# A change to a kernel

A Trainium2 kernel in raw Bass. Each change is traced through the code before it is run; then its result is given, and at the end why.

## The inputs

The reference program's inputs, by name, type and shape:

~~~text
L0_attn_u: float32 [2, 1024, 128]
L0_attn_in_proj_w: float32 [776, 128]
L0_attn_conv1d_w: float32 [512, 1, 7]
L0_attn_conv1d_b: float32 [512]
L0_attn_dt_bias: float32 [4]
L0_attn_A_log: float32 [4]
L0_attn_D_w: float32 [4, 256]
L0_attn_D_b: float32 [4]
L0_attn_rms_w: float32 [256]
L0_attn_outproj_w: float32 [128, 256]
L0_ffn_ln1_w: float32 [4, 128]
L0_ffn_ln2_w: float32 [4, 128]
L0_ffn_wq: float32 [4, 128, 1024]
L0_ffn_wk: float32 [4, 128, 256]
L0_ffn_wv: float32 [4, 128, 256]
L0_ffn_wo: float32 [4, 1024, 128]
L0_ffn_wr: float32 [4, 128, 8]
L0_ffn_wg: float32 [4, 8, 128, 256]
L0_ffn_wu: float32 [4, 8, 128, 256]
L0_ffn_wd: float32 [4, 8, 256, 128]
~~~

## The kernel

This version passes the check below. Parts that the changes do not touch are left out, as marked.

~~~python
from contextlib import ExitStack
import numpy as np
import concourse.bass as bass
from concourse import mybir
F32 = mybir.dt.float32
F32R = mybir.dt.float32r
BF16 = mybir.dt.bfloat16
U32 = mybir.dt.uint32
ALU = mybir.AluOpType
ACT = mybir.ActivationFunctionType
AX = mybir.AxisListType
P = 128
BATCH, SEQ, DM = 2, 1024, 128
TOK = BATCH * SEQ
NT = TOK // P
TB = SEQ // P
CW = 512
NC4 = TOK // CW
SH, SP, SN = 4, 64, 64
DI = SH * SP
TAPS = 7
PAD = TAPS // 2
RMS_EPS = 1e-5
LAYERS, NH, NKV, HD, FF, NE = 4, 16, 4, 64, 256, 8
REP = NH // NKV
QW = REP * HD
WQKV = 2 * QW + 2 * P
WLAY = 2 + NE + NKV * HD
WEXP = 3 * FF
THETA, EPS = 10000.0, 1e-5
CLIP = 100.0
QT_ORDER = [3, 4, 2, 5, 1, 6, 0, 7]
UNITS = [(b, p, qt, hh) for b in range(BATCH) for p in range(REP // 2) for qt in QT_ORDER for hh in range(2)]
NU = len(UNITS)
NPAIR = NU // 2
CHUNKS = [(u, part) for u in range(NU) for part in range(2 if UNITS[u][2] >= 4 else 1)]
CHUNK_OF = {c: n for n, c in enumerate(CHUNKS)}
NCH = len(CHUNKS)
LAG_N, LAG_T, LAG_PV = 1, 3, 3
R_PROB, R_PT = 5, 4
ROPES = SEQ // CW * 3
PARTS = 2 * ROPES
SIDE = {s: ("b1", k) for k, s in enumerate([1, 3, 5] + list(range(11, 29, 2)))}
SIDE |= {33 + 2 * k: ("b0", k) for k in range(PARTS)}
SIDE |= {57: ("wo", 0), 59: ("wo", 1), 7: ("wo", 2), 9: ("wo", 3)}
SPLIT = 29
LAG_HI, LAG_LO = 2, 3
HEAD = 12
SPLIT_1, SPLIT_0 = 4, 12
def chunk(u, part):
    n = CHUNK_OF.get((u % NU, part))
    return None if n is None else u // NU * NCH + n
def last_chunk(u):
    return chunk(u, 1) or chunk(u, 0)
def buffer_before(u):
    r = u % NU
    if r >= R_PROB:
        return u - R_PROB
    return u - r - 1 - (NU - 1 - r) % R_PROB if u >= NU else None
def side(s, last):
    if s < 0 or s % NU not in SIDE:
        return None
    kind, k = SIDE[s % NU]
    owner = s // NU - (kind == "wo" and k >= 2)
    if owner < 0 or last and (owner == 1 or kind == "b0"):
        return None
    return kind, k, owner
def side_before(s, last):
    while s > 0:
        s -= 1
        if side(s, last):
            return side(s, last)
    return None
ARENA = 20480
GU = NC4 * 2
ITER_GU, ITER_Y = 2 * GU, 2 * NC4
def build(nc, u_tok, u_feat, w_in, conv_w, w_scan_out, rope, w_attn, w_o, w_layer, w_expert, out):
    with ExitStack() as ctx:
        def sb(name, shape, dt=F32):
            return ctx.enter_context(nc.sbuf_tensor(name, shape, dt))
        def sem(name):
            return ctx.enter_context(nc.semaphore(name))
        x = sb("x", [P, NT, DM])
        x1 = sb("x1", [P, NT, DM])
        hT = sb("hT", [P, TOK])
        cos_t = sb("cos_t", [P, SEQ])
        sin_t = sb("sin_t", [P, SEQ])
        wqkv = sb("wqkv", [P, WQKV])
        wqk_hi = sb("wqk_hi", [P, WQKV], F32R)
        wqk_lo = sb("wqk_lo", [P, WQKV], F32R)
        h_hi = sb("h_hi", [P, TOK], F32R)
        h_lo = sb("h_lo", [P, TOK], F32R)
        wo = sb("wo", [P, 2, DM])
        wlay = sb("wlay", [P, WLAY])
# ... lines 95 to 123 left out
        at = [0]
        def cut(*dims, new=False):
            if new:
                at[0] = 0
            n = int(np.prod(dims))
            v = arena[:, at[0]:at[0] + n]
            at[0] += n
            assert at[0] <= ARENA
            if len(dims) == 2:
                v = v.rearrange("p (a b) -> p a b", b=dims[1])
            if len(dims) == 3:
                v = v.rearrange("p (a b c) -> p a b c", b=dims[1], c=dims[2])
            return v
        ra = cut(2, CW, new=True)
        rb = cut(2, CW)
        v_all = cut(NT, NKV * HD)
# ... lines 140 to 147 left out
        SEQP = SEQ + 2 * PAD
# ... lines 149 to 165 left out
        def cut_x1(*dims):
            n = int(np.prod(dims))
            v = x1[:, :, :].rearrange("p t d -> p (t d)")[:, x1_at[0]:x1_at[0] + n]
            x1_at[0] += n
            assert x1_at[0] <= NT * DM
            return v.rearrange("p (a b) -> p a b", b=dims[1]) if len(dims) == 2 else v
# ... lines 172 to 193 left out
        ps_s = ctx.enter_context(nc.psum_tensor("ps_s", [P, 2, 2 * CW], F32))
        ps_t = ctx.enter_context(nc.psum_tensor("ps_t", [P, 2, CW], F32))
        ps_o = ctx.enter_context(nc.psum_tensor("ps_o", [P, 2, CW], F32))
        def bank(i):
            if i < 4:
                return ps_s[:, i // 2, (i % 2) * CW:(i % 2 + 1) * CW]
            return (ps_t if i < 6 else ps_o)[:, i % 2, :]
# ... lines 201 to 206 left out
        s_wl = sem("s_wl")
# ... lines 208 to 242 left out
        s_hh = sem("s_hh")
        s_hl = sem("s_hl")
        s_hn = sem("s_hn")
        s_nt = sem("s_nt")
        s_ht = sem("s_ht")
        s_vn = sem("s_vn")
        s_v = sem("s_v")
        s_ve = sem("s_ve")
        s_vg = sem("s_vg")
        s_qk = sem("s_qk")
        s_rc = sem("s_rc")
        s_rs = sem("s_rs")
        s_hi = sem("s_hi")
        s_lo = sem("s_lo")
        s_s = sem("s_s")
        s_m = sem("s_m")
        s_e = sem("s_e")
        s_r = sem("s_r")
# ... lines 261 to 269 left out
        s_alone = sem("s_alone")
# ... lines 271 to 277 left out
        s_ya = sem("s_ya")
        s_fin = sem("s_fin")
        block = ctx.enter_context(nc.Block())
        def scan_unit(v):
            c, b, d = v // 4, v // 2 % 2, v % 2
            return c, b, d, b * TB + (c if d == 0 else TB - 1 - c)
        NV = 4 * TB
        def c_cols(t, d):
            b, lo = t // TB, t % TB * P
            return c_pad[d * SN:(d + 1) * SN, b, lo + 2 * d:lo + 2 * d + P]
        @block.sync
        def _(sp):
            sp.dma_start(wsm[:, :], w_in).then_inc(s_in, 16)
            sp.dma_start(hT[:, :], u_feat).then_inc(s_in, 16)
            sp.dma_start(wqkv[:, 264:318], conv_w).then_inc(s_in, 16)
            sp.dma_start(wqkv[:, 0:264], w_scan_out).then_inc(s_in, 16)
            sp.dma_start(x[:, :, :], u_tok).then_inc(s_u, 16)
            sp.dma_start(cos_t[:, :], rope[0]).then_inc(s_u, 16)
            sp.dma_start(sin_t[:, :], rope[1]).then_inc(s_u, 16)
            sp.dma_start(wlay[:, :], w_layer[0]).then_inc(s_wl, 16)
            sp.dma_start(wo[:, :, :], w_o[0]).then_inc(s_wo, 16)
            for q in range(2):
                sp.dma_start(wexp[:, q, :], w_expert[q]).then_inc(s_we[q], 16)
            sp.wait_ge(s_x, 1)
            sp.dma_start(wqkv[:, :], w_attn[0]).then_inc(s_wa, 16)
            with sp.Fori(0, LAYERS) as layer:
                with sp.Fori(0, NKV) as g:
# ... lines 305 to 307 left out
                    sp.wait_ge(s_ow, it * NC4 + NC4)
                    sp.dma_start(wo[:, :, :], w_o[it + 1]).then_inc(s_wo, 16)
                sp.wait_ge(s_hh, (layer * 2 + 2) * NC4)
                sp.wait_ge(s_rt, layer + 1)
                sp.dma_start(wlay[:, :], w_layer[layer + 1]).then_inc(s_wl, 16)
                with sp.Fori(0, NE // 2) as e2:
                    it = layer * (NE // 2) + e2
# ... lines 315 to 322 left out
            sp.wait_ge(s_wo, 16 * (LAYERS * NKV + 1))
            sp.wait_ge(s_wl, 16 * (LAYERS + 1))
            for q in range(2):
                sp.wait_ge(s_we[q], 16 * (LAYERS * NE // 2 + 1))
        @block.gpsimd
        def _(pool):
            steps = [0]
            def fill(ap, value):
                steps[0] += 1
                pool.memset(ap, value).then_inc(s_cstep, 1)
                return steps[0]
            def keep(ap, pattern, base, ch, fill_value):
                pool.affine_select(out=ap, in_=ap, compare_op=ALU.is_ge, fill=fill_value, base=base,
                                   pattern=pattern, channel_multiplier=ch).then_inc(s_const, 1)
# ... lines 337 to 346 left out
            fill(c_pad[:, :, SEQ + 1:SEQ + 2], 0.0)
            pool.wait_ge(s_cstep, steps[0])
            for m in (ident, ident_b):
                pool.affine_select(out=m[:, :], in_=m[:, :], compare_op=ALU.not_equal, fill=1.0, base=0,
# ... lines 351 to 358 left out
            pool.iota(iota8[:, :], pattern=[[1, NE]], base=0, channel_multiplier=0,
                      allow_small_or_imprecise_dtypes=True).then_inc(s_const, 1)
            pool.wait_ge(s_coef, 1)
            pool.wait_ge(s_tre, NT)
            for t in range(NT):
                ins = pool.tensor_tensor(
# ... lines 365 to 367 left out
            ins.then_inc(s_yi, 1)
            pool.wait_ge(s_coef, 2)
            for v in range(NV):
                c, b, d, t = scan_unit(v)
                if v >= 2:
                    pool.wait_ge(s_eg, v - 1)
                pool.tensor_tensor(
                    a_u[:, v % 2], tri[:, 2 + d, :].unsqueeze(1).to_broadcast([P, SH, P]),
                    a_dt[:, t, d * SH:(d + 1) * SH].unsqueeze(2).to_broadcast([P, SH, P]), ALU.mult)\
                    .then_inc(s_au, 1)
                if v >= 2:
                    pool.wait_ge(s_y, v - 1)
                pool.tensor_tensor(
                    xw[:, v % 2, :].rearrange("p (h e) -> p h e", h=SH),
# ... lines 382 to 384 left out
            def root(n):
                pool.wait_ge(s_var, n)
                pool.tensor_tensor(rstd[:, :], var[:, :], neg_half[:, :], ALU.pow).then_inc(s_pow, 1)
            root(1)
            root(2)
            pool.wait_ge(s_x, 2)
            pool.tensor_copy(x1[:, :, :], x[:, :, :]).then_inc(s_x1, 1)
            with pool.Fori(0, LAYERS) as layer:
                root(layer * 2 + 3)
                def item(half, i):
                    pool.wait_ge(s_rc, half * PARTS + 2 * i + 2)
                    pool.tensor_tensor(ra[:, i % 2, :], ra[:, i % 2, :], rb[:, i % 2, :], ALU.add)\
                        .then_inc(s_rs, 1)
                def group_v(it, g, b):
                    half = slice(b * TB, (b + 1) * TB)
                    pool.sem_inc(s_alone, 1)
                    pool.tensor_copy(v_g[:, half, :], v_all[:, half, bass.ts(g, HD)]).then_inc(s_vg, 1)
                def group(it, g, last):
                    for i in range(ROPES):
                        item(it * 2 + 1, i)
                    pool.wait_ge(s_pv, it * NPAIR + 1)
                    group_v(it, g, 1)
                    if not last:
                        for i in range(ROPES):
                            item(it * 2 + 2, i)
                            if i == 2:
                                pool.wait_ge(s_pv, it * NPAIR + NPAIR // 2)
                                group_v(it, g + 1, 0)
                pool.wait_ge(s_ve, layer * (NT // 2) + NT // 2)
                group_v(layer * NKV, 0, 0)
                for i in range(ROPES):
                    item(layer * NKV * 2, i)
                with pool.Fori(0, NKV - 1) as g:
                    group(layer * NKV + g, g, False)
                group(layer * NKV + NKV - 1, NKV - 1, True)
                root(layer * 2 + 4)
            root(2 * LAYERS + 3)
        @block.scalar
        def _(act):
            for b in range(BATCH):
# ... lines 425 to 432 left out
                for j in range(4):
                    act.wait_ge(s_conv, b * 4 + j + 1)
                    dst = xbT[:, j, b * SEQ:(b + 1) * SEQ] if j < 3 else c_pad[:, b, 1:SEQ + 1]
                    act.activation(dst, dst, ACT.Silu).then_inc(s_silu, 1)
            for t in range(NT):
                act.wait_ge(s_tr, t + 1)
                act.activation(xb[:, t, :], bank(t % 4)[:, 0:DI + P], ACT.Copy).then_inc(s_tre, 1)
            act.activation(exp_a[:, :], hc[:, 8:16], ACT.Exp).then_inc(s_as, 1)
            act.wait_ge(s_vs, 3)
# ... lines 442 to 473 left out
            def norm_out(n, w):
                for c in range(NC4):
                    act.wait_ge(s_nt, n * NC4 + c + 1)
                    act.activation(hT[:, c * CW:(c + 1) * CW], bank(c), ACT.Copy, scale=wlay[:, w:w + 1])\
                        .then_inc(s_ht, 1)
                    act.activation(h_hi[:, c * CW:(c + 1) * CW], bank(c), ACT.Copy, scale=wlay[:, w:w + 1])\
                        .then_inc(s_hh, 1)
            def qk_high(it):
                act.wait_ge(s_wa, it * 16 + 16)
                act.activation(wqk_hi[:, :], wqkv[:, :], ACT.Copy).then_inc(s_qhi, 1)
            def expert_high(q, loads):
                act.wait_ge(s_we[q], loads * 16)
                act.activation(wg_hi[:, q, :], wexp[:, q, 0:2 * FF], ACT.Copy).then_inc(s_ghi, 1)
            qk_high(0)
            with act.Fori(0, LAYERS) as layer:
                act.wait_ge(s_wl, layer * 16 + 16)
                norm_out(layer * 2, 0)
                for i in range(NT // 2):
                    act.wait_ge(s_v, layer * (NT // 2) + i + 1)
                    act.activation(v_all[:, 2 * i:2 * i + 2, :],
                                   bank(4 + i % 4).rearrange("p (t n) -> p t n", t=2), ACT.Copy)\
                        .then_inc(s_ve, 1)
                def high(b, half, i):
                    c, what = i // 3, i % 3
                    cols = slice(b * SEQ + c * CW, b * SEQ + (c + 1) * CW)
                    act.wait_ge(s_rs, half * ROPES + i + 1)
                    if what == 0:
                        act.activation(k_hi[:, cols], ra[:, i % 2, :], ACT.Copy).then_inc(s_hi, 1)
                    else:
                        h = 2 * (what - 1)
                        act.activation(qs[0:HD, h, cols], ra[0:HD, i % 2, :], ACT.Copy, scale=HD ** -0.5)
                        act.activation(qs[HD:P, h + 1, cols], ra[HD:P, i % 2, :], ACT.Copy,
                                       scale=HD ** -0.5).then_inc(s_hi, 1)
                def steps(it, s0, s1, last=False):
                    for s in range(s0, s1):
                        j2 = s - 1 - LAG_T - LAG_PV
                        if j2 >= 0 and j2 % 2 == 0 and not (last and j2 >= NU):
                            j = j2 // 2
                            b, p, qt, _ = UNITS[j2 % NU]
                            col = (b * TB + qt) * P
                            act.wait_ge(s_pv, it * NPAIR + j + 1)
                            act.activation(o_t[:, p, col:col + P], ps_o[:, 0, j % 4 * P:(j % 4 + 1) * P],
                                           ACT.Copy).then_inc(s_oe, 1)
                        u = s - LAG_T
                        if u >= 0 and not (last and u >= NU):
                            for part in range(2 if chunk(u, 1) else 1):
                                n = chunk(u, part)
                                k0, k1 = part * 4, min(UNITS[u % NU][2] + 1, part * 4 + 4)
                                act.wait_ge(s_t, it * NCH + n + 1)
                                if u >= R_PT:
                                    act.wait_ge(s_pv, it * NPAIR + (u - R_PT) // 2 + 1)
                                act.activation(prob_t[:, u % R_PT, k0:k1, :],
                                               ps_t[:, n % 2, 0:(k1 - k0) * P].rearrange("p (k n) -> p k n", n=P),
                                               ACT.Copy).then_inc(s_ev, 1)
                        if not (last and s >= NU):
                            act.wait_ge(s_m, it * NU + s + 1)
                            if buffer_before(s) is not None:
                                act.wait_ge(s_t, it * NCH + last_chunk(buffer_before(s)) + 1)
                            u = s % NU
                            w = (UNITS[u][2] + 1) * P
                            act.activation(prob[:, u % R_PROB, 0:w], ps_s[:, s % 2, 0:w], ACT.Exp,
                                           bias=negmax[:, u:u + 1], accum_out=rowsum[:, u:u + 1])\
                                .then_inc(s_e, 1)
                        if s == SPLIT:
                            act.wait_ge(s_qk, (it * 2 + 2) * PARTS)
                            qk_high(it + 1)
                        got = side(s - LAG_HI, last)
                        if got and got[0] != "wo" and got[1] % 2 == 1:
                            kind, k, o = got
                            if kind == "b1":
                                high(1, (it + o) * 2 + 1, k // 2)
                            else:
                                high(0, (it + o) * 2 + 2, k // 2)
                for i in range(ROPES):
                    high(0, layer * NKV * 2, i)
                steps(layer * NKV, 0, HEAD)
                with act.Fori(0, NKV - 1) as g:
                    steps(layer * NKV + g, HEAD, NU + HEAD)
                steps(layer * NKV + NKV - 1, HEAD, NU + HEAD, last=True)
                act.wait_ge(s_s, (layer + 1) * NKV * NU)
                expert_high(0, layer * (NE // 2) + 1)
# ... lines 555 to 570 left out
        def _(dve):
            vs = [0]
            def step(ins):
                vs[0] += 1
                ins.then_inc(s_vs, 1)
                dve.wait_ge(s_vs, vs[0])
# ... lines 577 to 579 left out
            for b in range(BATCH):
                for j in range(4):
# ... lines 582 to 585 left out
                    for k in range(1, TAPS):
                        cstep[0] += 1
                        dve.wait_ge(s_vn, cstep[0])
                        ins = dve.scalar_tensor_tensor(out=dst, in0=proj[:, j, k:k + SEQ], scalar=cw[:, j, k:k + 1],
                                                       in1=dst, op0=ALU.mult, op1=ALU.add)
                        ins.then_inc(s_vn if k < TAPS - 1 else s_conv, 1)
            N_CONV = cstep[0]
            dve.wait_ge(s_dd, 1)
# ... lines 594 to 665 left out
            def squares(src, width, chain):
                for t in range(NT):
                    ins = dve.tensor_tensor_reduce(out=sq_for(width, t), in0=src[:, t, :], in1=src[:, t, :], scale=1.0,
                                                   scalar=0.0, op0=ALU.mult, op1=ALU.add,
                                                   accum_out=ssq[:, t:t + 1])
                chain(ins)
                dve.tensor_scalar(var[:, :], ssq[:, :], 1.0 / width, EPS, ALU.mult, ALU.add).then_inc(s_var, 1)
            def sq_for(width, t):
                return hn[:, t, :] if width == DM else flat[:, t * DI:(t + 1) * DI]
# ... lines 675 to 688 left out
            def moments(chain):
                for t in range(NT):
                    chain(dve.bn_stats(bn[:, t % 2, :], x[:, t, :]))
                    ins = dve.bn_aggr(mean_var[:, t, :], bn[:, t % 2, :])
                chain(ins)
                dve.tensor_scalar(var[:, :], mean_var[:, :, 1], EPS, None, ALU.add).then_inc(s_var, 1)
            moments(step)
            dve.wait_ge(s_pow, 2)
# ... lines 697 to 701 left out
            def qk_low(it):
                dve.wait_ge(s_qhi, it + 1)
                dve.tensor_tensor(wqk_lo[:, :], wqkv[:, :], wqk_hi[:, :].bitcast(F32), ALU.subtract)\
                    .then_inc(s_qlo, 1)
            def expert_low(q, n):
                dve.wait_ge(s_ghi, n)
                dve.tensor_tensor(wg_lo[:, q, :], wexp[:, q, 0:2 * FF], wg_hi[:, q, :].bitcast(F32), ALU.subtract)\
                    .then_inc(s_glo, 1)
            def h_low(n):
                for c in range(NC4):
                    cols = slice(c * CW, (c + 1) * CW)
                    dve.wait_ge(s_hh, n * NC4 + c + 1)
                    dve.tensor_tensor(h_lo[:, cols], hT[:, cols], h_hi[:, cols].bitcast(F32), ALU.subtract)\
                        .then_inc(s_hl, 1)
            qk_low(0)
            def norm(n, between=None):
                def chain(ins):
                    ins.then_inc(s_vn, 1)
                    dve.wait_ge(s_vn, N_CONV + n + 1)
                squares(x, DM, chain)
                if between:
                    between()
                dve.wait_ge(s_pow, n + 3)
                for t in range(NT):
                    ins = dve.tensor_scalar(hn[:, t, :], x[:, t, :], rstd[:, t:t + 1], None, ALU.mult)
                    if t % 4 == 3:
                        ins.then_inc(s_hn, 1)
            with dve.Fori(0, LAYERS) as layer:
                norm(layer * 2)
                h_low(layer * 2)
                def multiply(half, k, src):
                    i, c = k // 2, k // 6
                    dve.wait_ge(s_qk, half * PARTS + k + 1)
                    if i >= 2:
                        dve.wait_ge(s_lo, half * ROPES + i - 1)
                    dst, table = ((ra, cos_t), (rb, sin_t))[k % 2]
                    dve.tensor_tensor(dst[:, i % 2, :], src, table[:, c * CW:(c + 1) * CW], ALU.mult)\
                        .then_inc(s_rc, 1)
                def low(b, half, i):
                    c, what = i // 3, i % 3
                    cols = slice(b * SEQ + c * CW, b * SEQ + (c + 1) * CW)
                    dve.wait_ge(s_hi, half * ROPES + i + 1)
                    if what == 0:
                        dve.tensor_tensor(k_lo[:, cols], ra[:, i % 2, :], k_hi[:, cols].bitcast(F32),
                                          ALU.subtract).then_inc(s_lo, 1)
                    else:
                        h = 2 * (what - 1)
                        dve.scalar_tensor_tensor(
                            out=qs[HD:P, h, cols], in0=ra[0:HD, i % 2, :], scalar=HD ** -0.5,
                            in1=qs[0:HD, h, cols].bitcast(F32), op0=ALU.mult, op1=ALU.subtract)
                        dve.scalar_tensor_tensor(
                            out=qs[0:HD, h + 1, cols], in0=ra[HD:P, i % 2, :], scalar=HD ** -0.5,
                            in1=qs[HD:P, h + 1, cols].bitcast(F32), op0=ALU.mult, op1=ALU.subtract)\
                            .then_inc(s_lo, 1)
                def add_heads(it, c, src):
                    dve.wait_ge(s_ow, it * NC4 + c + 1)
                    dve.tensor_tensor(x[:, 4 * c:4 * c + 4, :], src.rearrange("p (t d) -> p t d", t=4),
                                      x[:, 4 * c:4 * c + 4, :], ALU.add).then_inc(s_xa, 1)
                def steps(it, s0, s1, last=False):
                    for s in range(s0, s1):
                        if not (last and s >= NU):
                            u = s % NU
                            w = (UNITS[u][2] + 1) * P
                            dve.wait_ge(s_s, it * NU + s + 1)
                            dve.tensor_reduce(negmax[:, u:u + 1], ps_s[:, s % 2, 0:w], AX.X, ALU.max,
                                              negate=True).then_inc(s_m, 1)
                        u = s - LAG_N
                        if u >= 0 and not (last and u >= NU):
                            dve.wait_ge(s_e, it * NU + u + 1)
                            c = u % NU
                            dve.reciprocal(rrow[:, c:c + 1], rowsum[:, c:c + 1]).then_inc(s_r, 1)
                            dve.wait_ge(s_r, it * NU + u + 1)
                            ap = prob[:, c % R_PROB, 0:(UNITS[c][2] + 1) * P]
                            dve.tensor_scalar(ap, ap, rrow[:, c:c + 1], None, ALU.mult).then_inc(s_p, 1)
                        got = side(s - 1, last)
                        if got:
                            kind, k, o = got
                            if kind == "wo":
                                add_heads(it + o, k, ps_o[:, 1, :])
                            else:
                                multiply((it + o) * 2 + (1 if kind == "b1" else 2), k, ps_o[:, 1, :])
                        got = side(s - LAG_LO, last)
                        if got and got[0] != "wo" and got[1] % 2 == 1:
                            kind, k, o = got
                            if kind == "b1":
                                low(1, (it + o) * 2 + 1, k // 2)
                            else:
                                low(0, (it + o) * 2 + 2, k // 2)
                        if s == SPLIT:
                            qk_low(it + 1)
                half = layer * NKV * 2
                for k in range(PARTS + 2):
                    if k < PARTS:
                        multiply(half, k, bank(k % 4))
                    if k >= 3 and k % 2 == 1:
                        low(0, half, k // 2 - 1)
                steps(layer * NKV, 0, HEAD)
                with dve.Fori(0, NKV - 1) as g:
                    steps(layer * NKV + g, HEAD, NU + HEAD)
                steps(layer * NKV + NKV - 1, HEAD, NU + HEAD, last=True)
                dve.wait_ge(s_xa, (layer + 1) * NKV * NC4)
                xf = x[:, :, :].rearrange("p t d -> p (t d)")
                rv = [0]
                def rstep(ins, alone=False):
                    rv[0] += 1
                    ins.then_inc(s_rv, 1)
                    dve.wait_ge(s_rv, layer * 14 + rv[0])
                    if alone:
                        dve.sem_inc(s_alone, 1)
# ... lines 811 to 814 left out
                dve.wait_ge(s_rt, layer + 1)
                dve.tensor_reduce(r1[:, :], logits, AX.X, ALU.max).then_inc(s_rmax, 1)
                dve.wait_ge(s_rmax, layer + 1)
                rstep(dve.tensor_tensor(pe_[:, :, :], logits, r1[:, :].unsqueeze(2).to_broadcast([P, NT, NE]),
# ... lines 819 to 883 left out
        def _(pe):
# ... lines 885 to 933 left out
            for v in range(NV + 1):
                if v < NV:
# ... lines 936 to 943 left out
                    pe.matmul(bank(2 + v % 2)[:, 0:P], xbT[rows, 2, t * P:(t + 1) * P], c_cols(t, d),
                              start=True, stop=True).then_inc(s_eg, 1)
                if v >= 1:
                    products(v - 1)
# ... lines 948 to 975 left out
            pe.wait_ge(s_x, 1)
            def split_product(dst, w_hi, w_lo, cols):
                pe.matmul(dst, w_hi, h_hi[:, cols], start=True, stop=False)
                pe.matmul(dst, w_hi, h_lo[:, cols], start=False, stop=False)
                return pe.matmul(dst, w_lo, h_hi[:, cols], start=False, stop=True)
            def norm_t(n):
                for c in range(NC4):
                    pe.wait_ge(s_hn, n * NC4 + c + 1)
                    for t4 in range(4):
                        ins = pe.transpose(bank(c)[:, t4 * P:(t4 + 1) * P], hn[:, 4 * c + t4, :], ident[:, :])
                    ins.then_inc(s_nt, 1)
            with pe.Fori(0, LAYERS) as layer:
                norm_t(layer * 2)
                pe.wait_ge(s_wl, layer * 16 + 16)
                for i in range(NT // 2):
                    pe.wait_ge(s_ht, layer * 2 * NC4 + i // 2 + 1)
                    if i >= 4:
                        pe.wait_ge(s_ve, layer * (NT // 2) + i - 3)
                    for k in range(2):
                        t = 2 * i + k
                        ins = pe.matmul(bank(4 + i % 4)[:, k * 256:(k + 1) * 256], hT[:, t * P:(t + 1) * P],
                                        wlay[:, 2 + NE:WLAY], start=True, stop=True)
                    ins.then_inc(s_v, 1)
                def part(k, b, dst):
                    i = k // 2
                    c, what = i // 3, i % 3
                    col = 2 * QW if what == 0 else (what - 1) * P
                    col += k % 2 * (P if what == 0 else QW)
                    split_product(dst, wqk_hi[:, col:col + P], wqk_lo[:, col:col + P],
                                  slice(b * SEQ + c * CW, b * SEQ + (c + 1) * CW)).then_inc(s_qk, 1)
                def heads_out(it, c, dst):
                    for t4 in range(4):
                        t = 4 * c + t4
                        for p in range(2):
                            ins = pe.matmul(dst[:, t4 * P:(t4 + 1) * P], o_t[:, p, t * P:(t + 1) * P],
                                            wo[:, p, :], start=(p == 0), stop=(p == 1))
                    ins.then_inc(s_ow, 1)
                def steps(it, s0, s1, last=False):
                    for s in range(s0, s1):
                        if not (last and s >= NU):
                            b, p, qt, hh = UNITS[s % NU]
                            if s % (NU // 2) == 0:
                                pe.wait_ge(s_lo, (it * 2 + s // (NU // 2)) * ROPES + ROPES)
                            if s >= 2:
                                pe.wait_ge(s_e, it * NU + s - 1)
# ... lines 1021 to 1045 left out
                        if j2 >= 0 and j2 % 2 == 0 and not (last and j2 >= NU):
                            j = j2 // 2
                            b, p, qt, _ = UNITS[j2 % NU]
                            if j % (NPAIR // 2) == 0:
                                pe.wait_ge(s_vg, it * 2 + j // (NPAIR // 2) + 1)
                            pe.wait_ge(s_ev, it * NCH + last_chunk(j2 + 1) + 1)
                            if j >= 1:
# ... lines 1053 to 1058 left out
                                        start=(kt == 0), stop=(kt == qt))
                            ins.then_inc(s_pv, 1)
                        got = side(s, last)
                        if got:
                            kind, k, o = got
                            before = side_before(s, last)
                            if before is None:
                                pe.wait_ge(s_rc, (it * 2 + 1) * PARTS)
                            elif before[0] == "wo":
                                pe.wait_ge(s_xa, (it + before[2]) * NC4 + before[1] + 1)
                            else:
                                pe.wait_ge(s_rc, ((it + before[2]) * 2 + (1 if before[0] == "b1" else 2)) * PARTS
                                           + before[1] + 1)
                            if kind == "b1":
                                part(k, 1, ps_o[:, 1, :])
                            if kind == "b0":
                                if k == 0:
                                    pe.wait_ge(s_qlo, it + o + 2)
                                part(k, 0, ps_o[:, 1, :])
                            if kind == "wo":
                                if k == 0:
                                    pe.wait_ge(s_wo, (it + o) * 16 + 16)
                                if k % 2 == 0:
                                    pe.wait_ge(s_oe, (it + o) * NPAIR + (k // 2 + 1) * NPAIR // 2)
                                heads_out(it + o, k, ps_o[:, 1, :])
                half = layer * NKV * 2
                pe.wait_ge(s_qlo, layer * NKV + 1)
                for k in range(PARTS):
                    if k % (PARTS // 2) == 0:
                        pe.wait_ge(s_hl, layer * 2 * NC4 + k // (PARTS // 2) + 1)
                    if k >= 4:
                        pe.wait_ge(s_rc, half * PARTS + k - 3)
                    part(k, 0, bank(k % 4))
                pe.wait_ge(s_hl, (layer * 2 + 1) * NC4)
                pe.wait_ge(s_ve, layer * (NT // 2) + NT // 2)
                steps(layer * NKV, 0, HEAD)
                with pe.Fori(0, NKV - 1) as g:
                    steps(layer * NKV + g, HEAD, NU + HEAD)
                steps(layer * NKV + NKV - 1, HEAD, NU + HEAD, last=True)
                pe.wait_ge(s_xa, (layer + 1) * NKV * NC4)
                norm_t(layer * 2 + 1)
                for t in range(NT):
                    pe.wait_ge(s_ht, layer * 2 * NC4 + NC4 + t // 4 + 1)
                    ins = pe.matmul(ps_o[:, 0, t * NE:(t + 1) * NE], hT[:, t * P:(t + 1) * P], wlay[:, 2:2 + NE],
                                    start=True, stop=True)
                ins.then_inc(s_rt, 1)
                with pe.Fori(0, NE // 2) as e2:
                    it = layer * (NE // 2) + e2
                    pe.wait_ge(s_rv, layer * 14 + 2)
                    pe.wait_ge(s_hl, (layer * 2 + 2) * NC4)
                    pe.wait_ge(s_glo, layer * (NE + 1) + e2 * 2 + 1)
                    for m in range(ITER_GU + 2):
# ... lines 1111 to 1135 left out
def layouts(a):
    def tokens(v):
        return np.ascontiguousarray(v.reshape(NT, P, DM).transpose(1, 0, 2))
# ... lines 1139 to 1149 left out
    def rows(v):
        return np.broadcast_to(v[None], (P, v.size))
    small = np.concatenate([cw, cb, rms, rows(a["L0_attn_dt_bias"]), rows(a["L0_attn_dt_bias"]),
                            rows(a["L0_attn_A_log"]), rows(a["L0_attn_A_log"]), rows(a["L0_attn_D_b"])], axis=1)
    wout = a["L0_attn_outproj_w"].T.reshape(2, P, DM).transpose(1, 0, 2).reshape(P, -1)
    dw = a["L0_attn_D_w"].T.reshape(2, P, SH).transpose(1, 0, 2).reshape(P, -1)
    scan_out = np.concatenate([wout, dw], axis=1)
    inv = (np.float32(1.0) / np.float32(THETA) ** (np.arange(0, HD, 2, dtype=np.float32) / np.float32(HD)))
    f = np.arange(SEQ, dtype=np.float32)[:, None] * inv.astype(np.float32)
    c, s = np.cos(f).T, np.sin(f).T
    rope = np.stack([np.concatenate([c, c, c, c]), np.concatenate([-s, s, -s, s])]).astype(np.float32)
    half = np.concatenate([np.arange(HD // 2, HD), np.arange(HD // 2)])
    wq = a["L0_ffn_wq"].reshape(LAYERS, DM, NKV, REP, HD)
    wk = a["L0_ffn_wk"].reshape(LAYERS, DM, NKV, 1, HD)
    attn = np.concatenate([wq, wq[..., half], wk, wk, wk[..., half], wk[..., half]], axis=3)
    attn = attn.transpose(0, 2, 1, 3, 4).reshape(LAYERS * NKV, DM, WQKV)
    w_o = a["L0_ffn_wo"].reshape(LAYERS, NKV, 2, P, DM).transpose(0, 1, 3, 2, 4).reshape(LAYERS * NKV, P, 2, DM)
    lay = np.concatenate([a["L0_ffn_ln1_w"][:, :, None], a["L0_ffn_ln2_w"][:, :, None], a["L0_ffn_wr"],
                          a["L0_ffn_wv"]], axis=2)
    wd = a["L0_ffn_wd"].reshape(LAYERS, NE, 2, P, DM).transpose(0, 1, 3, 2, 4).reshape(LAYERS, NE, P, 2 * DM)
    exp = np.concatenate([a["L0_ffn_wg"], a["L0_ffn_wu"], wd], axis=3).reshape(LAYERS * NE, P, -1)
    def ahead(v, n):
        return np.concatenate([v, v[:n]])
# ... lines 1173 to 1176 left out
def kernel(**inputs):
    import concourse.bacc as bacc
    from concourse.bass_utils import run_bass_kernel_spmd
    arrays = {n: np.ascontiguousarray(v) for n, v in layouts({k: np.asarray(v) for k, v in inputs.items()}).items()}
    nc = bacc.Bacc("TRN2", target_bir_lowering=False, num_devices=1)
    aps = {n: nc.dram_tensor(n, v.shape, F32, kind="ExternalInput").ap() for n, v in arrays.items()}
    out = nc.dram_tensor("out", (P, NT, DM), F32, kind="ExternalOutput").ap()
    build(nc, out=out, **aps)
    r = run_bass_kernel_spmd(nc, [arrays], core_ids=[0])
    return r.results[0]["out"].transpose(1, 0, 2).reshape(BATCH, SEQ, DM)
~~~

## The check

Each version is built for the chip and then run in the instruction-level simulator with its race detector on. The run must end, and the outputs must be finite and agree with the reference within bounds. A version can fail by a data race, a semaphore race, a deadlock, NaN or inf, wrong values, a read of memory that it has not written, or a refusal by the build. The simulator fills memory that was never written with NaN and refuses most reads of bytes that still belong to an earlier tile. The race detector takes semaphore waits and drains, with what follows from them, as order. Queue order serves between TensorE's matmuls and transposes, except in the row-tile case below; on another engine it does not order a compute instruction's write after an earlier compute instruction's read, whatever the distance. It also counts as data races, when nothing orders them, two engines on one PSUM bank and 32-partition quadrant, reads included; two matmuls from different row tiles of one tiling mode into one bank and quadrant; and two Pool instructions in which different Q7 cores both read or both write the same 16 partitions, the cores being counted from each operand's start partition. A wait on an engine's compute instruction covers its earlier compute instructions. Most reads of SBUF or PSUM bytes last written under another tensor's name are refused, padding included.

## Change 1, to the kernel above

~~~diff
--- before.py
+++ after.py
@@ -24,7 +24,7 @@
 LAYERS, NH, NKV, HD, FF, NE = 4, 16, 4, 64, 256, 8
 REP = NH // NKV
 QW = REP * HD
-WQKV = 2 * QW + 2 * P
+WQKV = QW + P
 WLAY = 2 + NE + NKV * HD
 WEXP = 3 * FF
 THETA, EPS = 10000.0, 1e-5
@@ -39,12 +39,12 @@
 LAG_N, LAG_T, LAG_PV = 1, 3, 3
 R_PROB, R_PT = 5, 4
 ROPES = SEQ // CW * 3
-PARTS = 2 * ROPES
-SIDE = {s: ("b1", k) for k, s in enumerate([1, 3, 5] + list(range(11, 29, 2)))}
-SIDE |= {33 + 2 * k: ("b0", k) for k in range(PARTS)}
-SIDE |= {57: ("wo", 0), 59: ("wo", 1), 7: ("wo", 2), 9: ("wo", 3)}
-SPLIT = 29
-LAG_HI, LAG_LO = 2, 3
+ROT = HD // 2
+SIDE = {s: ("b1", k) for k, s in enumerate([1, 4, 11, 14, 17, 20])}
+SIDE |= {29 + 3 * k: ("b0", k) for k in range(ROPES)}
+SIDE |= {51: ("wo", 0), 53: ("wo", 1), 7: ("wo", 2), 9: ("wo", 3)}
+SPLIT = 22
+LAG_HI, LAG_LO = 5, 6
 HEAD = 12
 SPLIT_1, SPLIT_0 = 4, 12
 def chunk(u, part):
@@ -65,6 +65,8 @@
     if owner < 0 or last and (owner == 1 or kind == "b0"):
         return None
     return kind, k, owner
+def half_of(it, item):
+    return (it + item[2]) * 2 + (1 if item[0] == "b1" else 2)
 def side_before(s, last):
     while s > 0:
         s -= 1
@@ -85,6 +87,7 @@
         hT = sb("hT", [P, TOK])
         cos_t = sb("cos_t", [P, SEQ])
         sin_t = sb("sin_t", [P, SEQ])
+        q_sb = sb("q_sb", [P, 2, CW])
         wqkv = sb("wqkv", [P, WQKV])
         wqk_hi = sb("wqk_hi", [P, WQKV], F32R)
         wqk_lo = sb("wqk_lo", [P, WQKV], F32R)
@@ -251,6 +254,8 @@
         s_vg = sem("s_vg")
         s_qk = sem("s_qk")
         s_rc = sem("s_rc")
+        s_qc = sem("s_qc")
+        s_rp = sem("s_rp")
         s_rs = sem("s_rs")
         s_hi = sem("s_hi")
         s_lo = sem("s_lo")
@@ -281,6 +286,10 @@
         def scan_unit(v):
             c, b, d = v // 4, v // 2 % 2, v % 2
             return c, b, d, b * TB + (c if d == 0 else TB - 1 - c)
+        def rotated(engine, i, n, src):
+            c, m = i // 3, n ^ 1
+            to, fr = slice(n * ROT, (n + 1) * ROT), slice(m * ROT, (m + 1) * ROT)
+            return engine.tensor_tensor(rb[to, i % 2, :], src[fr, :], sin_t[fr, c * CW:(c + 1) * CW], ALU.mult)
         NV = 4 * TB
         def c_cols(t, d):
             b, lo = t // TB, t % TB * P
@@ -391,8 +400,13 @@
             pool.tensor_copy(x1[:, :, :], x[:, :, :]).then_inc(s_x1, 1)
             with pool.Fori(0, LAYERS) as layer:
                 root(layer * 2 + 3)
-                def item(half, i):
-                    pool.wait_ge(s_rc, half * PARTS + 2 * i + 2)
+                def item(half, i, shared=False):
+                    pool.wait_ge(s_qc, half * ROPES + i + 1)
+                    for n in range(2 if shared else 4):
+                        ins = rotated(pool, i, n, q_sb[:, i % 2, :])
+                    ins.then_inc(s_rp, 1)
+                    pool.wait_ge(s_rp, half * ROPES + i + 1)
+                    pool.wait_ge(s_rc, half * ROPES + i + 1)
                     pool.tensor_tensor(ra[:, i % 2, :], ra[:, i % 2, :], rb[:, i % 2, :], ALU.add)\
                         .then_inc(s_rs, 1)
                 def group_v(it, g, b):
@@ -410,10 +424,10 @@
                             if i == 2:
                                 pool.wait_ge(s_pv, it * NPAIR + NPAIR // 2)
                                 group_v(it, g + 1, 0)
+                for i in range(ROPES):
+                    item(layer * NKV * 2, i, shared=True)
                 pool.wait_ge(s_ve, layer * (NT // 2) + NT // 2)
                 group_v(layer * NKV, 0, 0)
-                for i in range(ROPES):
-                    item(layer * NKV * 2, i)
                 with pool.Fori(0, NKV - 1) as g:
                     group(layer * NKV + g, g, False)
                 group(layer * NKV + NKV - 1, NKV - 1, True)
@@ -488,11 +502,11 @@
             with act.Fori(0, LAYERS) as layer:
                 act.wait_ge(s_wl, layer * 16 + 16)
                 norm_out(layer * 2, 0)
-                for i in range(NT // 2):
-                    act.wait_ge(s_v, layer * (NT // 2) + i + 1)
-                    act.activation(v_all[:, 2 * i:2 * i + 2, :],
-                                   bank(4 + i % 4).rearrange("p (t n) -> p t n", t=2), ACT.Copy)\
-                        .then_inc(s_ve, 1)
+                def copy_q(half, i, src):
+                    act.wait_ge(s_qk, half * ROPES + i + 1)
+                    if i >= 2:
+                        act.wait_ge(s_rs, half * ROPES + i - 1)
+                    act.activation(q_sb[:, i % 2, :], src, ACT.Copy).then_inc(s_qc, 1)
                 def high(b, half, i):
                     c, what = i // 3, i % 3
                     cols = slice(b * SEQ + c * CW, b * SEQ + (c + 1) * CW)
@@ -535,17 +549,23 @@
                                            bias=negmax[:, u:u + 1], accum_out=rowsum[:, u:u + 1])\
                                 .then_inc(s_e, 1)
                         if s == SPLIT:
-                            act.wait_ge(s_qk, (it * 2 + 2) * PARTS)
+                            act.wait_ge(s_qk, (it * 2 + 2) * ROPES)
                             qk_high(it + 1)
+                        got = side(s - 1, last)
+                        if got and got[0] != "wo":
+                            copy_q(half_of(it, got), got[1], ps_o[:, 1, :])
                         got = side(s - LAG_HI, last)
-                        if got and got[0] != "wo" and got[1] % 2 == 1:
-                            kind, k, o = got
-                            if kind == "b1":
-                                high(1, (it + o) * 2 + 1, k // 2)
-                            else:
-                                high(0, (it + o) * 2 + 2, k // 2)
-                for i in range(ROPES):
-                    high(0, layer * NKV * 2, i)
+                        if got and got[0] != "wo":
+                            high(got[0] == "b1", half_of(it, got), got[1])
+                for i in range(NT // 2):
+                    if i < ROPES:
+                        copy_q(layer * NKV * 2, i, bank(4 + i % 4))
+                    if i >= 1 and i - 1 < ROPES:
+                        high(0, layer * NKV * 2, i - 1)
+                    act.wait_ge(s_v, layer * (NT // 2) + i + 1)
+                    act.activation(v_all[:, 2 * i:2 * i + 2, :],
+                                   bank(i % 4).rearrange("p (t n) -> p t n", t=2), ACT.Copy)\
+                        .then_inc(s_ve, 1)
                 steps(layer * NKV, 0, HEAD)
                 with act.Fori(0, NKV - 1) as g:
                     steps(layer * NKV + g, HEAD, NU + HEAD)
@@ -729,14 +749,16 @@
             with dve.Fori(0, LAYERS) as layer:
                 norm(layer * 2)
                 h_low(layer * 2)
-                def multiply(half, k, src):
-                    i, c = k // 2, k // 6
-                    dve.wait_ge(s_qk, half * PARTS + k + 1)
+                def multiply(half, i, src, shared=False):
+                    c = i // 3
+                    dve.wait_ge(s_qk, half * ROPES + i + 1)
                     if i >= 2:
                         dve.wait_ge(s_lo, half * ROPES + i - 1)
-                    dst, table = ((ra, cos_t), (rb, sin_t))[k % 2]
-                    dve.tensor_tensor(dst[:, i % 2, :], src, table[:, c * CW:(c + 1) * CW], ALU.mult)\
-                        .then_inc(s_rc, 1)
+                    ins = dve.tensor_tensor(ra[:, i % 2, :], src, cos_t[:, c * CW:(c + 1) * CW], ALU.mult)
+                    if shared:
+                        for n in range(2, 4):
+                            ins = rotated(dve, i, n, src)
+                    ins.then_inc(s_rc, 1)
                 def low(b, half, i):
                     c, what = i // 3, i % 3
                     cols = slice(b * SEQ + c * CW, b * SEQ + (c + 1) * CW)
@@ -779,22 +801,17 @@
                             if kind == "wo":
                                 add_heads(it + o, k, ps_o[:, 1, :])
                             else:
-                                multiply((it + o) * 2 + (1 if kind == "b1" else 2), k, ps_o[:, 1, :])
+                                multiply(half_of(it, got), k, ps_o[:, 1, :])
                         got = side(s - LAG_LO, last)
-                        if got and got[0] != "wo" and got[1] % 2 == 1:
-                            kind, k, o = got
-                            if kind == "b1":
-                                low(1, (it + o) * 2 + 1, k // 2)
-                            else:
-                                low(0, (it + o) * 2 + 2, k // 2)
+                        if got and got[0] != "wo":
+                            low(got[0] == "b1", half_of(it, got), got[1])
                         if s == SPLIT:
                             qk_low(it + 1)
-                half = layer * NKV * 2
-                for k in range(PARTS + 2):
-                    if k < PARTS:
-                        multiply(half, k, bank(k % 4))
-                    if k >= 3 and k % 2 == 1:
-                        low(0, half, k // 2 - 1)
+                for i in range(ROPES + 1):
+                    if i < ROPES:
+                        multiply(layer * NKV * 2, i, bank(4 + i % 4), shared=True)
+                    if i >= 1:
+                        low(0, layer * NKV * 2, i - 1)
                 steps(layer * NKV, 0, HEAD)
                 with dve.Fori(0, NKV - 1) as g:
                     steps(layer * NKV + g, HEAD, NU + HEAD)
@@ -986,21 +1003,9 @@
                     ins.then_inc(s_nt, 1)
             with pe.Fori(0, LAYERS) as layer:
                 norm_t(layer * 2)
-                pe.wait_ge(s_wl, layer * 16 + 16)
-                for i in range(NT // 2):
-                    pe.wait_ge(s_ht, layer * 2 * NC4 + i // 2 + 1)
-                    if i >= 4:
-                        pe.wait_ge(s_ve, layer * (NT // 2) + i - 3)
-                    for k in range(2):
-                        t = 2 * i + k
-                        ins = pe.matmul(bank(4 + i % 4)[:, k * 256:(k + 1) * 256], hT[:, t * P:(t + 1) * P],
-                                        wlay[:, 2 + NE:WLAY], start=True, stop=True)
-                    ins.then_inc(s_v, 1)
-                def part(k, b, dst):
-                    i = k // 2
+                def project(i, b, dst):
                     c, what = i // 3, i % 3
-                    col = 2 * QW if what == 0 else (what - 1) * P
-                    col += k % 2 * (P if what == 0 else QW)
+                    col = QW if what == 0 else (what - 1) * P
                     split_product(dst, wqk_hi[:, col:col + P], wqk_lo[:, col:col + P],
                                   slice(b * SEQ + c * CW, b * SEQ + (c + 1) * CW)).then_inc(s_qk, 1)
                 def heads_out(it, c, dst):
@@ -1063,34 +1068,49 @@
                             kind, k, o = got
                             before = side_before(s, last)
                             if before is None:
-                                pe.wait_ge(s_rc, (it * 2 + 1) * PARTS)
+                                pass
                             elif before[0] == "wo":
                                 pe.wait_ge(s_xa, (it + before[2]) * NC4 + before[1] + 1)
                             else:
-                                pe.wait_ge(s_rc, ((it + before[2]) * 2 + (1 if before[0] == "b1" else 2)) * PARTS
-                                           + before[1] + 1)
+                                pe.wait_ge(s_rc, half_of(it, before) * ROPES + before[1] + 1)
+                                pe.wait_ge(s_qc, half_of(it, before) * ROPES + before[1] + 1)
                             if kind == "b1":
-                                part(k, 1, ps_o[:, 1, :])
+                                project(k, 1, ps_o[:, 1, :])
                             if kind == "b0":
                                 if k == 0:
                                     pe.wait_ge(s_qlo, it + o + 2)
-                                part(k, 0, ps_o[:, 1, :])
+                                project(k, 0, ps_o[:, 1, :])
                             if kind == "wo":
                                 if k == 0:
                                     pe.wait_ge(s_wo, (it + o) * 16 + 16)
                                 if k % 2 == 0:
                                     pe.wait_ge(s_oe, (it + o) * NPAIR + (k // 2 + 1) * NPAIR // 2)
                                 heads_out(it + o, k, ps_o[:, 1, :])
-                half = layer * NKV * 2
                 pe.wait_ge(s_qlo, layer * NKV + 1)
-                for k in range(PARTS):
-                    if k % (PARTS // 2) == 0:
-                        pe.wait_ge(s_hl, layer * 2 * NC4 + k // (PARTS // 2) + 1)
-                    if k >= 4:
-                        pe.wait_ge(s_rc, half * PARTS + k - 3)
-                    part(k, 0, bank(k % 4))
+                pe.wait_ge(s_wl, layer * 16 + 16)
+                for i in range(4 + NT // 2):
+                    k = {0: 0, 1: 1, 2: 2, 3: 3, 6: 4, 8: 5}.get(i)
+                    if k is not None:
+                        pe.wait_ge(s_hl, layer * 2 * NC4 + k // 3 + 1)
+                        if k >= 4:
+                            pe.wait_ge(s_rc, layer * NKV * 2 * ROPES + k - 3)
+                            pe.wait_ge(s_qc, layer * NKV * 2 * ROPES + k - 3)
+                        project(k, 0, bank(4 + k % 4))
+                    if i >= 4:
+                        v = i - 4
+                        pe.wait_ge(s_ht, layer * 2 * NC4 + v // 2 + 1)
+                        pe.wait_ge(s_hh, layer * 2 * NC4 + max(v // 2, min(v, 3)) + 1)
+                        if v >= 4:
+                            pe.wait_ge(s_ve, layer * (NT // 2) + v - 3)
+                        for k in range(2):
+                            t = 2 * v + k
+                            ins = pe.matmul(bank(v % 4)[:, k * 256:(k + 1) * 256], hT[:, t * P:(t + 1) * P],
+                                            wlay[:, 2 + NE:WLAY], start=True, stop=True)
+                        ins.then_inc(s_v, 1)
                 pe.wait_ge(s_hl, (layer * 2 + 1) * NC4)
                 pe.wait_ge(s_ve, layer * (NT // 2) + NT // 2)
+                pe.wait_ge(s_rc, layer * NKV * 2 * ROPES + ROPES)
+                pe.wait_ge(s_qc, layer * NKV * 2 * ROPES + ROPES)
                 steps(layer * NKV, 0, HEAD)
                 with pe.Fori(0, NKV - 1) as g:
                     steps(layer * NKV + g, HEAD, NU + HEAD)
@@ -1157,11 +1177,10 @@
     inv = (np.float32(1.0) / np.float32(THETA) ** (np.arange(0, HD, 2, dtype=np.float32) / np.float32(HD)))
     f = np.arange(SEQ, dtype=np.float32)[:, None] * inv.astype(np.float32)
     c, s = np.cos(f).T, np.sin(f).T
-    rope = np.stack([np.concatenate([c, c, c, c]), np.concatenate([-s, s, -s, s])]).astype(np.float32)
-    half = np.concatenate([np.arange(HD // 2, HD), np.arange(HD // 2)])
+    rope = np.stack([np.concatenate([c, c, c, c]), np.concatenate([s, -s, s, -s])]).astype(np.float32)
     wq = a["L0_ffn_wq"].reshape(LAYERS, DM, NKV, REP, HD)
     wk = a["L0_ffn_wk"].reshape(LAYERS, DM, NKV, 1, HD)
-    attn = np.concatenate([wq, wq[..., half], wk, wk, wk[..., half], wk[..., half]], axis=3)
+    attn = np.concatenate([wq, wk, wk], axis=3)
     attn = attn.transpose(0, 2, 1, 3, 4).reshape(LAYERS * NKV, DM, WQKV)
     w_o = a["L0_ffn_wo"].reshape(LAYERS, NKV, 2, P, DM).transpose(0, 1, 3, 2, 4).reshape(LAYERS * NKV, P, 2, DM)
     lay = np.concatenate([a["L0_ffn_ln1_w"][:, :, None], a["L0_ffn_ln2_w"][:, :, None], a["L0_ffn_wr"],
~~~

### Trace

1. The diff, hunk by hunk.
- `WQKV` falls from 768 to 384: `wqkv`, `wqk_hi`, `wqk_lo` shrink.
- `PARTS` goes, `ROT` = 32; `SIDE` has b1 at 1, 4, 11, 14, 17, 20, b0 at 29 to 44 in steps of 3, wo at 51, 53, 7, 9; `SPLIT` 22; lags 5, 6.
- New: `half_of`, `q_sb` [128, 2, 512], `s_qc`, `s_rp`, and `rotated`, which writes `rb[to]` from `src[fr]` times `sin_t[fr]`.
- Pool `item` rotates from `q_sb`; the first six items move before `group_v`.
- ACT: `copy_q` copies PSUM to `q_sb`; the V evacuation moves to `bank(i % 4)`, interleaved.
- DVE: `multiply` once per item; in the prologue it reads `bank(4 + i % 4)` and rotates blocks 2, 3.
- PE: `project` replaces `part`; projections go to banks 4 to 7, V to banks 0 to 3; new waits on `s_qc`, `s_hh`.
- `layouts`: sine signs swap, permuted weights go.

2. Space and names. `q_sb` adds 4096 bytes per partition; three tensors lose 384 × 4 each, 4608 bytes; the total falls by 512. The loads into `wqkv[:, 264:318]` and `[:, 0:264]` end below 384. `col = QW` gives columns 256:384, the last legal slice. Every printed use of `PARTS` is removed; parts of `steps` and `layouts` are left out. `got[0] == "b1"` is a bool and multiplies `SEQ` as 0 or 1.

3. Operands. Pool `rotated` reads `q_sb` and `sin_t`, both SBUF, so GpSimd stays out of PSUM. Both inputs start at `fr`. DVE `rotated` has one PSUM input, `src[fr, :]`, and one SBUF input. Outputs start at 0, 32, 64, 96. `q_sb` is first read after `pool.wait_ge(s_qc, half * ROPES + i + 1)`, incremented by the `copy_q` that writes it under that name. No printed operand breaks a rule.

4. Values. Old: `rb[0:32]` = x[32:64] × (−s), `rb[32:64]` = x[0:32] × s. New, n = 0: `fr` = 32:64, where the table [s, −s, s, −s] holds −s; n = 1: `fr` = 0:32, holding s. n = 2 and 3 repeat this at 64:128. In shared items Pool fills rows 0:64 and DVE rows 64:128, so the slot is complete. The arithmetic agrees with the old form.

5. Removed V block on PE. Its waits were `s_wl`, `s_ht`, `s_ve`; all return. V now overwrites banks 0 to 3, which `norm_out` reads twice each. `s_hh` values at layer 0 for v = 0, 1, 2, 3: max(0,0)+1 = 1, then 2, 3, 4, each the second read of bank v. For v = 4 to 7, `s_ve >= v - 3` covers the copy of v − 4. That wait frees the banks.

6. Prologue progress, layer 0. PE projects k = 0 to 3 on `s_qlo` 1 and `s_hl` 1, 1, 1, 2, then v = 0 at i = 4. ACT: `copy_q` 0, V copy 0, `copy_q` 1, `high` 0 on `s_rs` 1. Pool item 0 needs `s_qc` 1 and `s_rc` 1; DVE gives `s_rc` 1 on `s_qk` 1. DVE then runs `multiply` 1, `low` 0 on `s_hi` 1, `multiply` 2 on `s_lo` 1. PE k = 4 (i = 6, bank 4) waits `s_rc` 1 and `s_qc` 1; k = 5 (i = 8, bank 5) waits for 2 and 2, then v = 4 needs `s_ve` 1. ACT's V copy 4 needs `s_v` 5, which depends on those and on `s_ht` and `s_hh` from `norm_out`, which ACT issues before `copy_q` 0. Every wait is met by earlier work, so no cycle forms.

7. Who reads bank 4 after projection 0? ACT: `act.wait_ge(s_qk, half * ROPES + i + 1)`, value 1, then `act.activation(q_sb[:, i % 2, :], src, ACT.Copy)` with `src = bank(4)`, all 128 partitions. DVE: `dve.wait_ge(s_qk, half * ROPES + i + 1)`, also 1, then `dve.tensor_tensor(ra[:, i % 2, :], src, cos_t...)` with `src = bank(4)`, all 128 partitions, and two `rotated` reads of rows 96:128 and 64:96.
Does any wait put one reader behind the other? For i = 0 the `i >= 2` waits are skipped on both engines. DVE's earlier waits, in `h_low`, are on `s_hh` 1 to 4, incremented in `norm_out` before `copy_q`; DVE never waits on `s_qc`. ACT's earlier waits are `s_wl` and `s_nt`; its first wait that leads back to `s_rc` is `s_rs` 1 in `high` 0, issued after `copy_q` 0 and 1. Both readers are released by one increment of `s_qk`.
The Trainium skill, "PSUM — Partial Sum Buffer", states that two engines on one bank and quadrant collide even when both only read, ScalarE against VectorE included, and that colliding readers mostly get wrong data. The check counts the same pair. Two unordered reads of bank 4 stand in all four quadrants.

8. The later items. i = 1 repeats this on bank 5 at `s_qk` 2. For i = 2, ACT waits `s_rs` 1 and DVE waits `s_lo` 1; both concern item 0, not the partner's read of bank 6. In `steps`, `side(s - 1, last)` sends `copy_q` and `multiply` to `ps_o[:, 1, :]` at the same step; at s = 2, half 1, both wait `s_qk` 7. ACT's preceding wait `s_m` covers DVE's `tensor_reduce` of that step, which is issued before `multiply`. The pair recurs for each item up to the last b1 item of layer 3.

9. Slot reuse in SBUF. `q_sb` slot i % 2 is rewritten after `s_rs >= half * ROPES + i - 1`, the add of item i − 2, which followed `s_rp`. For i = 0, 1 of a new half, ACT's `high` 5 of the previous half has waited on `s_rs`: b1 item 5 at step 25 precedes b0 `copy_q` 0 at step 30. Pool's `rb` writes follow `s_qc`, hence that same add. DVE's `rb` writes follow `s_lo`, which follows `s_hi` and `s_rs`. The add follows `s_rp` and `s_rc`; the Trainium skill, "GPSIMD Engine Reference", asks for such a wait where one core reads what another wrote. The four Pool rotations of an item touch disjoint row blocks of each operand.

10. Steady schedule, `NU` = 64. DVE `multiply` k runs at step s + 1 and needs `low` k − 2: b1 k = 2 at 12 after 7, k = 4 at 18 after 17, k = 5 at 21 after 20; b0 k at 30 + 3k after 29 + 3k. The last `low` falls at 26 for b1 and 50 for b0, before PE's `s_lo` waits at 32 and 64. `SPLIT` 22 waits `s_qk` 12 at it = 0, given at PE step 20; b0 k = 0 at 29 waits `s_qlo` 2. The `pass` for `before is None` is covered by the waits `s_rc` 6 and `s_qc` 6 ahead of `steps`. `high` for b0 k = 0 overwrites `k_hi` at step 34, after `s_m` 35, past the batch 0 scores ending at 31; the score matmuls themselves are left out. The counts hold through the modulo at steps 64 to 75.

11. Weighing. Space, operands, values, slot reuse and semaphore counts close, and no deadlock appears. The unordered ACT and DVE reads of bank 4 in the layer 0 prologue lack an ordering on every schedule and come before any result that depends on them; the same pair on banks 5 to 7 and on `ps_o[:, 1, :]` follows. A refusal of the partition-shifted Pool operands is not supported by the printed lines. The forecast is a data race, a PSUM bank conflict between `copy_q` and `multiply`.

Verdict before the run: it fails with a data race (chance of passing: 4 in 100).

### Result

The version failed with a data race.

~~~text
PsumBankConflict: PSUM bank conflict (core 0): DVE READ(ps_t) and the earlier Activation READ(ps_t) both use PSUM bank 4, partitions 0-31, and nothing orders them: the earlier instruction is Activation instruction #208 and engine DVE is only synchronized with Activation instructions through #207.
Prior Instruction I-1045 : ACT Activation wait:S[s_qk]>=R[Activation_tmp_1042] out=[dt.float32@q_sb_set:[[1024, 128], [1, 512]]] in=[dt.float32@ps_t_set:[[1024, 128], [1, 512]], 0, 1, 0] func=ActivationFunctionType.Copy  update:S[s_qc]++1
Current Instruction I-4213 : DVE TensorTensor wait:S[s_qk]>=R[DVE_tmp_4210] out=[dt.float32@arena_set:[[20480, 128], [1, 512]]] in=[dt.float32@ps_t_set:[[1024, 128], [1, 512]], dt.float32@cos_t_set:[[1024, 128], [1, 512]]] op=AluOpType.mult 
~~~

## Trying a fix

Step 7 found it: Activation I-1045 is `copy_q` 0 and DVE I-4213 is `multiply` 0, both released by `s_qk` on bank 4. `multiply` must follow the copy through `s_qc`, in every item. Separately, Pool's shifted rotations need ordering after its earlier full-width instructions.

~~~diff
--- before.py
+++ after.py
@@ -402,4 +402,5 @@
                 root(layer * 2 + 3)
                 def item(half, i, shared=False):
+                    pool.wait_ge(s_rs, half * ROPES + i)
                     pool.wait_ge(s_qc, half * ROPES + i + 1)
                     for n in range(2 if shared else 4):
@@ -414,4 +415,5 @@
                     pool.sem_inc(s_alone, 1)
                     pool.tensor_copy(v_g[:, half, :], v_all[:, half, bass.ts(g, HD)]).then_inc(s_vg, 1)
+                    pool.wait_ge(s_vg, it * 2 + b + 1)
                 def group(it, g, last):
                     for i in range(ROPES):
@@ -424,5 +426,5 @@
                             if i == 2:
                                 pool.wait_ge(s_pv, it * NPAIR + NPAIR // 2)
-                                group_v(it, g + 1, 0)
+                                group_v(it + 1, g + 1, 0)
                 for i in range(ROPES):
                     item(layer * NKV * 2, i, shared=True)
@@ -752,5 +754,5 @@
                 def multiply(half, i, src, shared=False):
                     c = i // 3
-                    dve.wait_ge(s_qk, half * ROPES + i + 1)
+                    dve.wait_ge(s_qc, half * ROPES + i + 1)
                     if i >= 2:
                         dve.wait_ge(s_lo, half * ROPES + i - 1)
~~~

`s_qc` implies `s_qk`, and `copy_q` needs only earlier adds, so no cycle forms. Rotations at 32:64 run on Q7 cores 0 and 1, while the preceding add or `group_v` uses cores 2 and 3 there; the `s_rs` and `s_vg` waits order them. The `s_vg` counts are 8 per layer: 1, then `it * 2 + 2` and `it * 2 + 3`. Left-out lines and arena overlays remain the risk, and passing is more likely than not. Chance of passing: 77 in 100.

The patched version passed the check.

The run confirms that the patched version has no data race left under the check; it was not run on a chip. `s_qc` orders the readers, which cures the fault, and gives up the overlap of the two reads of a bank. The Pool waits were not tested alone. Two forecast phrases are wrong: `copy_q` also needs `s_qk`, and each layer's first `s_vg` count is `layer * NKV * 2 + 1`, 1 only in layer 0.

## Why change 1 failed

The rule: two engines may not access one PSUM bank and quadrant unordered, reads included. It stands in the check, and the Trainium skill, "PSUM — Partial Sum Buffer", agrees. On a chip the error and the wrong data would be expected whenever the two overlap (not run).

In the original kernel `multiply` also read PSUM on `s_qk`, but no printed ACT line read a result of `part`.

The trace in hindsight. Step 7 decided it. The message reports partitions 0-31; the other three quadrants, and the repeats of step 8, follow from the code but are not in the message. Step 2 rested on left-out lines for leftover uses of `PARTS`, and step 10 on the left-out score matmuls. The runs reached the simulator, so no leftover `PARTS` broke the build, and the build accepted the partition-shifted Pool operands of steps 3 and 11. Step 9 closed the Pool rotations by disjoint rows within one item and did not test them against the previous item's add under the check's Q7 rule. The patched version adds waits there and passes, but no run shows whether the check would have refused it without them.

To carry over. When a change adds a second engine that reads a matmul result in PSUM, list every reader of that bank with its wait. Two readers on different engines that touch one bank and 32-partition quadrant, released by the same TensorE increment with no other order between them, can collide, even though both only read.
